# A change to a kernel

A Trainium2 kernel in Tile. Each change is traced through the code before it is run; then its result is given, and at the end why.

## The inputs

From the reference program:

~~~python
kernel_name = 'mk_seq_postln_d1_jaxref_r4_9f0d09'
~~~

The reference program's inputs, by name, type and shape:

~~~text
L0_attn_query: float32 [16, 512, 256]
L0_attn_wq: float32 [256, 256]
L0_attn_wk: float32 [256, 256]
L0_attn_wv: float32 [256, 256]
L0_attn_wo: float32 [256, 256]
L0_attn_Aq: float32 [256, 8]
L0_attn_Bq: float32 [8, 256]
L0_attn_Av: float32 [256, 8]
L0_attn_Bv: float32 [8, 256]
L0_ffn_W_exp: float32 [256, 1024]
L0_ffn_b_exp: float32 [1024]
L0_ffn_up_weights: float32 [10, 512, 2, 2]
L0_ffn_up_bias: float32 [1024]
L0_ffn_down_weights: float32 [10, 512, 2, 2]
L0_ffn_W_con: float32 [1024, 256]
L0_ffn_b_con: float32 [256]
L0_ffn_down_bias: float32 [256]
~~~

## The kernel

This version passes the check below.

~~~python
from collections import deque
from contextlib import ExitStack
import numpy as np
import concourse.bass as bass
import concourse.tile as tile
from concourse import mybir
from concourse.masks import make_identity
from concourse._compat import with_exitstack
F32 = mybir.dt.float32
BF16 = mybir.dt.bfloat16
AF = mybir.ActivationFunctionType
ALU = mybir.AluOpType
PSUM = bass.MemoryType.PSUM
P = 128
NH = 16
DH = 16
HG = 32
NG = P // HG
NS = 10
NSP = 7
LN_EPS = 1e-5
MASKED = -float(2**30)
HUGE = 3.0e38
LORA_SCALE = 32.0 / 8.0
QK_SCALE = 1.0 / DH**0.5
BEHIND = 3
@with_exitstack
def decoder_layer(
    ctx: ExitStack,
    tc: tile.TileContext,
    x: bass.AP,
    xT: bass.AP,
    wq: bass.AP,
    wk: bass.AP,
    wv: bass.AP,
    wo: bass.AP,
    lora_in: bass.AP,
    wexpT: bass.AP,
    coef: bass.AP,
    up_bias: bass.AP,
    wcon: bass.AP,
    biases: bass.AP,
    rope: bass.AP,
    paths: bass.AP,
    out: bass.AP,
):
    nc = tc.nc
    B, T, D = x.shape
    NT = T // P
    NC = D // P
    DHID = wcon.shape[0]
    NHC = DHID // P
    DA = D + 1
    NQ = NC * 2
    const = ctx.enter_context(tc.tile_pool(name="const", bufs=1))
    small = ctx.enter_context(tc.tile_pool(name="small", bufs=2))
    ring2 = ctx.enter_context(tc.tile_pool(name="ring2", bufs=2))
    zpool = ctx.enter_context(tc.tile_pool(name="z", bufs=3))
    ppool = ctx.enter_context(tc.tile_pool(name="probs", bufs=3))
    hpool = ctx.enter_context(tc.tile_pool(name="hid", bufs=1))
    dram = ctx.enter_context(tc.tile_pool(name="dram", bufs=4, space=bass.MemoryType.DRAM))
    ps_w = ctx.enter_context(tc.tile_pool(name="ps_w", bufs=3, space=PSUM))
    ps_a = ctx.enter_context(tc.tile_pool(name="ps_a", bufs=1, space=PSUM))
    ps_b = ctx.enter_context(tc.tile_pool(name="ps_b", bufs=1, space=PSUM))
    ps_pv = ctx.enter_context(tc.tile_pool(name="ps_pv", bufs=1, space=PSUM))
    def bank(name, shape):
        return ps_w.tile(shape, F32, tag="w", name=name)
    wqk = const.tile([P, NC, 2 * D], F32, name="wqk")
    wv_sb = const.tile([P, NC, D], F32, name="wv_sb")
    wo_sb = const.tile([P, NC, D], F32, name="wo_sb")
    rope_sb = const.tile([P, 2, T], F32, name="rope_sb")
    lora = const.tile([8, 4, D], F32, name="lora")
    nc.scalar.dma_start(wqk[:, :, 0:D], wq.rearrange("(c p) e -> p c e", p=P))
    nc.sync.dma_start(lora, lora_in)
    xTs, zs = {}, {}
    def load_xT(b):
        xTs[b] = ring2.tile([P, NC, T], F32, tag="xT", name=f"xT_{b}")
        nc.sync.dma_start(xTs[b], xT[b].rearrange("(c p) t -> p c t", p=P))
    def load_x(b):
        zs[b] = zpool.tile([P, NT, D], F32, tag="z", name=f"z_{b}")
        nc.sync.dma_start(zs[b], x[b].rearrange("(t p) d -> p t d", p=P))
    load_xT(0)
    nc.scalar.dma_start(wqk[:, :, D : 2 * D], wk.rearrange("(c p) e -> p c e", p=P))
    nc.scalar.dma_start(wv_sb, wv.rearrange("(c p) e -> p c e", p=P))
    nc.sync.dma_start(rope_sb, rope)
    early = hpool.tile([P, NHC * T], F32, tag="h", name="early")
    ya = early[:, 0 : NHC * DA].rearrange("p (c d) -> p c d", d=DA)
    nfac = NHC * (2 * P - 2)
    factors = [early[:, NHC * DA : NHC * DA + nfac], None]
    def load_factors(side):
        nc.scalar.dma_start(factors[side], paths[:, side, :])
    coefs = const.tile([P, 2, NS - NSP, NHC, 2], F32, name="coefs")
    ubias = const.tile([P, NHC], F32, name="ubias")
    wdn = const.tile([P, NHC, D], F32, name="wdn")
    bias2 = const.tile([P, 2, D], F32, name="bias2")
    yb = const.tile([P, NHC * DA], F32, name="yb")
    wup = yb[:, 0 : NC * DHID].rearrange("p (c e) -> p c e", c=NC)
    factors[1] = yb[:, 0:nfac]
    def load_more(n):
        if n == 0:
            load_factors(0)
        elif n == 1:
            nc.scalar.dma_start(ya, wexpT.rearrange("(c p) d -> p c d", p=P))
        elif n == 2:
            nc.scalar.dma_start(wdn, wcon.rearrange("(c p) d -> p c d", p=P))
            nc.scalar.dma_start(coefs, coef)
        elif n == 3:
            load_factors(1)
        else:
            nc.scalar.dma_start(ubias, up_bias)
            nc.scalar.dma_start(wo_sb, wo.rearrange("(c p) e -> p c e", p=P))
            nc.scalar.dma_start(bias2, biases.partition_broadcast(P))
    hbias = const.tile([P, NHC], F32, name="hbias")
    causal = const.tile([P, T], F32, name="causal")
    nc.vector.memset(causal, 0.0)
    nc.gpsimd.affine_select(
        out=causal[:, T - P : T],
        in_=causal[:, T - P : T],
        pattern=[[-1, P]],
        compare_op=ALU.is_ge,
        fill=MASKED,
        base=0,
        channel_multiplier=1,
    )
    junk = const.tile([P, T], BF16, name="junk")
    ones_row = const.tile([NG, T], F32, name="ones_row")
    nc.vector.memset(ones_row, 1.0)
    ident = const.tile([P, P], F32, name="ident")
    make_identity(nc, ident)
    power = const.tile([P, NT], F32, name="power")
    nc.gpsimd.memset(power, -0.5)
    lead = const.tile([P, 1], F32, name="lead")
    rest = const.tile([P, 1], F32, name="rest")
    odd = const.tile([P, 1], F32, name="odd")
    for ap, most, some, rows in ((lead, 0.0, 1.0, 1), (rest, 1.0, 0.0, 1), (odd, 1.0, 0.0, DH)):
        nc.gpsimd.memset(ap, most)
        for g in range(NG):
            nc.gpsimd.memset(ap[HG * g : HG * g + rows, :], some)
    warm = const.tile([P, 1], F32, name="warm")
    nc.scalar.activation(warm, power[:, 0:1], AF.Exp)
    for n, w_sb in ((0, wqk), (2, wv_sb)):
        for c in range(NC):
            pl = bank(f"pl_{n}_{c}", [P, D])
            nc.tensor.matmul(
                pl, lora[:, n, c * P : (c + 1) * P], lora[:, n + 1, :], start=True, stop=True
            )
            nc.vector.scalar_tensor_tensor(
                w_sb[:, c, 0:D], pl, LORA_SCALE, w_sb[:, c, 0:D], ALU.mult, ALU.add
            )
    NR = 3
    qz, kz, vaugs, mxs = [], [], [], []
    for r in range(NR):
        qz.append([const.tile([P, 2, T], F32, name=f"qz{r}_{c}") for c in range(NC)])
        kz.append([const.tile([P, 2, T], F32, name=f"kz{r}_{c}") for c in range(NC)])
    for r in range(2):
        vaugs.append(const.tile([P, NT, NH // 2, 2 * HG + 2], F32, name=f"vaug{r}"))
    for c in range(NC):
        mxs.append(const.tile([P, 2, NG, NT], F32, name=f"mx{c}"))
    def slots(ap, first, count):
        return ap.rearrange("(g i) t -> g i t", i=HG)[:, first : first + count, :]
    for r in range(2):
        nc.gpsimd.memset(vaugs[r], 1.0)
    def block(side, r):
        at = NHC * ((2 << r) - 2)
        return factors[side][:, at : at + NHC * (2 << r)]
    def multiply_paths(side, r):
        m = 1 << r
        if side == 0:
            cur = block(side, r).rearrange("p (c two m) -> p c two m", c=NHC, two=2)
            prev = block(side, r - 1).rearrange("p (c o m) -> p c o m", c=NHC, o=1)
            prev = prev.to_broadcast([P, NHC, 2, m])
        else:
            cur = block(side, r).rearrange("p (c m two) -> p c m two", c=NHC, two=2)
            prev = block(side, r - 1).rearrange("p (c m o) -> p c m o", c=NHC, o=1)
            prev = prev.to_broadcast([P, NHC, m, 2])
        nc.vector.tensor_tensor(cur, cur, prev, ALU.mult)
    def within_chunk(side, c, y, cols):
        pb = bank(f"fold_{side}_{c}", [P, cols])
        nc.tensor.matmul(
            pb, block(side, NSP - 1)[:, c * P : (c + 1) * P], y[:, c, :], start=True, stop=True
        )
        nc.scalar.copy(y[:, c, :], pb)
    def across_chunks(side, s, c, y, cols):
        pair = (c, c ^ (1 << (s - NSP)))
        parts = {}
        def begin():
            for one, other in (pair, pair[::-1]):
                t = small.tile([P, cols], F32, tag="cross", name=f"x_{side}_{s}_{one}", bufs=4)
                nc.scalar.activation(
                    t, y[:, other, :], AF.Identity, scale=coefs[:, side, s - NSP, one, 1:2]
                )
                parts[one] = t
        def rest():
            for one in pair:
                nc.vector.scalar_tensor_tensor(
                    y[:, one, :], y[:, one, :], coefs[:, side, s - NSP, one, 0:1], parts[one],
                    ALU.mult, ALU.add,
                )
        return begin, rest
    def across_by_products(side, s, c, y, cols):
        pair = (c, c ^ (1 << (s - NSP)))
        parts = {}
        def begin():
            for one in pair:
                d = small.tile([P, 2, P], F32, tag="diag", name=f"d_{side}_{s}_{one}", bufs=4)
                for i in range(2):
                    nc.scalar.activation(
                        d[:, i, :],
                        ident,
                        AF.Identity,
                        scale=coefs[:, side, s - NSP, one, i : i + 1],
                    )
                parts[one] = d
        def rest():
            for one, other in (pair, pair[::-1]):
                ps = bank(f"pd_{side}_{s}_{one}", [P, cols])
                for i, chunk in enumerate((one, other)):
                    nc.tensor.matmul(
                        ps, parts[one][:, i, :], y[:, chunk, :], start=(i == 0), stop=(i == 1)
                    )
                parts["ps", one] = ps
            for one in pair:
                nc.scalar.copy(y[:, one, :], parts["ps", one])
        return begin, rest
    def all_across(side, y, cols):
        stages = range(NSP, NS) if side == 0 else range(NS - 1, NSP - 1, -1)
        for s in stages:
            for c in range(NHC):
                if not c & (1 << (s - NSP)):
                    by = across_by_products if side == 0 else across_chunks
                    yield by(side, s, c, y, cols)
    def mixed(one, two):
        one, two = list(one), list(two)
        keyed = [((i + 0.5) / len(q), n, t) for n, q in enumerate((one, two)) for i, t in enumerate(q)]
        return [t for _, _, t in sorted(keyed, key=lambda k: k[:2])]
    def up_done(d, half):
        pt = bank(f"ptw_{d}_{half}", [P, 4, P])
        for n in range(4):
            nc.tensor.transpose(pt[:, n, :], ya[:, 4 * half + n, d * P : (d + 1) * P], ident)
        nc.vector.tensor_copy(
            wup[:, d, half * 4 * P : (half + 1) * 4 * P],
            pt.rearrange("p n q -> p (n q)"),
        )
    def idle():
        pass
    def all_within(side, y, cols):
        for r in range(1, NSP):
            yield idle, lambda r=r: multiply_paths(side, r)
        for c in range(NHC):
            yield idle, lambda c=c: within_chunk(side, c, y, cols)
    def fold_tasks():
        def up():
            yield from all_across(0, ya, DA)
            yield idle, lambda: nc.vector.tensor_add(
                hbias, ya[:, :, D : D + 1].rearrange("p c o -> p (c o)"), ubias
            )
            yield idle, lambda: nc.vector.tensor_add(
                bias2[:, 0, :], bias2[:, 0, :], bias2[:, 1, :]
            )
        def down():
            yield from all_across(1, wdn, D)
            yield from all_within(1, wdn, D)
        last = [
            (idle, lambda d=d, half=half: up_done(d, half))
            for d in range(NC)
            for half in range(2)
        ]
        return list(all_within(0, ya, DA)), mixed(down(), up()) + last
    def project(b, side, c):
        pq = bank(f"pqk_{b}_{side}_{c}", [P, T])
        e = side * D + c * P
        for d in range(NC):
            nc.tensor.matmul(
                pq, wqk[:, d, e : e + P], xTs[b][:, d, :], start=(d == 0), stop=(d == NC - 1)
            )
        own = (qz, kz)[side][b % NR][c][:, 0, :]
        if side == 0 and b == 1:
            nc.scalar.mul(own, pq, QK_SCALE)
        elif side == 0:
            nc.vector.tensor_scalar(own, pq, QK_SCALE, None, ALU.mult)
        elif b < 2:
            nc.scalar.copy(own, pq)
        else:
            nc.vector.tensor_copy(own, pq)
        swap = ring2.tile([P, T], F32, tag="swap", name=f"swap_{b}_{side}_{c}", bufs=4)
        for e in range(2):
            nc.sync.dma_start(
                swap.rearrange("(i two) t -> i two t", two=2)[:, e, :],
                own.rearrange("(i two) t -> i two t", two=2)[:, 1 - e, :],
            )
        return swap
    def turn(b, side, c, step):
        swap = state["pr", b, side, c]
        z = (qz, kz)[side][b % NR][c]
        engine = nc.vector if b == 0 and c == 0 else nc.gpsimd
        if step == 0:
            engine.tensor_tensor(z[:, 0, :], z[:, 0, :], rope_sb[:, 0, :], ALU.mult)
            return
        if step == 1:
            engine.tensor_tensor(swap, swap, rope_sb[:, 1, :], ALU.mult)
            return
        engine.tensor_tensor(z[:, 0, :], z[:, 0, :], swap, ALU.add)
    def part(b, side, c, step):
        z = (qz, kz)[side][b % NR][c]
        if step == 1:
            nc.sync.dma_start(
                slots(z[:, 0, :], DH, 1), ones_row.rearrange("g (o t) -> g o t", o=1)
            )
        elif side == 0:
            nc.scalar.activation(z[:, 1, :], z[:, 0, :], AF.Identity, scale=rest)
        else:
            nc.scalar.activation(z[:, 1, :], z[:, 0, :], AF.Identity, scale=odd, bias=lead)
    def project_v(b, t):
        pv = bank(f"pvv_{b}_{t}", [P, D])
        for d in range(NC):
            nc.tensor.matmul(
                pv,
                xTs[b][:, d, t * P : (t + 1) * P],
                wv_sb[:, d, :],
                start=(d == 0),
                stop=(d == NC - 1),
            )
        nc.scalar.copy(
            vaugs[b % 2][:, t, :, 1 : 1 + 2 * HG].rearrange("p g (h i e) -> p g h i e", h=2, e=2)[
                :, :, :, :, 0
            ],
            pv.rearrange("p (g h i) -> p g h i", h=2, i=DH),
        )
    PER_QUAD = 5
    SLOTS = (((0, 0),), ((0, 1),), ((1, 0), (3, 0)), ((1, 1), (3, 1)))
    GROUPS = ((0,), (1, 3), (2,))
    def width(block):
        return T - block * P
    def largest(b, c, par, placed):
        q, k_ = qz[b % NR][c], kz[b % NR][c]
        mms, later = [], []
        for block, pair, ps, at in placed:
            n, t = width(block), NT - 1 - block
            for i in range(2):
                g = 2 * pair + i
                rows = slice(HG * g, HG * g + (HG if par else DH))
                mms.append(
                    lambda i=i, rows=rows, at=at, n=n, t=t, ps=ps: nc.tensor.matmul(
                        ps[:, i, at : at + n],
                        q[rows, par, t * P : n],
                        k_[rows, par, 0:n],
                        start=True,
                        stop=True,
                    )
                )
                later.append(
                    lambda i=i, at=at, n=n, t=t, g=g, ps=ps: nc.vector.tensor_tensor_reduce(
                        out=junk[:, 0:n],
                        in0=ps[:, i, at : at + n],
                        in1=causal[:, T - n : T],
                        scale=-1.0,
                        scalar=HUGE,
                        op0=ALU.add,
                        op1=ALU.min,
                        accum_out=mxs[c][:, par, g, t : t + 1],
                    )
                )
        return mms, lambda: [f() for f in later]
    def place_largest(b, c):
        pt = bank(f"ptm_{b}_{c}", [HG, P])
        nc.tensor.transpose(pt, mxs[c].rearrange("p e g t -> p (e g t)"), ident)
        mT = ring2.tile([HG, P], F32, tag="mT", name=f"mT_{b}_{c}")
        nc.scalar.copy(mT, pt)
        rows = dram.tile([HG, P], F32, tag="rows", name=f"rows_{b}_{c}")
        nc.sync.dma_start(rows, mT)
        of = rows.rearrange("(e g t) q -> e g (t q)", e=2, t=NT)
        q = qz[b % NR][c]
        for par, first in ((0, DH), (1, 0)):
            row = slots(q[:, par, :], first, 1)
            nc.sync.dma_start(row.rearrange("g o t -> g (o t)"), of[par])
    state = {}
    def weights(b, c, par, placed):
        qt, kt = qz[b % NR][c], kz[b % NR][c]
        group = placed[0][0]
        key = ("pT", b, c, par, group)
        if key not in state:
            state[key] = ppool.tile(
                [P, NG, T], F32, tag="pT", name=f"pT_{b}_{c}_{par}_{group}"
            )
        pT = state[key]
        mms = []
        for block, pair, ps, at in placed:
            n = width(block)
            for i in range(2):
                g = 2 * pair + i
                rows = slice(HG * g, HG * g + (HG if par else DH + 1))
                mms.append(
                    lambda i=i, rows=rows, at=at, n=n, k=block, ps=ps: nc.tensor.matmul(
                        ps[:, i, at : at + n],
                        kt[rows, par, k * P : (k + 1) * P],
                        qt[rows, par, k * P : T],
                        start=True,
                        stop=True,
                    )
                )
        def after():
            for pair in range(2):
                mine = [(block, ps, at) for block, r, ps, at in placed if r == pair]
                if not mine:
                    continue
                n = sum(width(block) for block, _, _ in mine)
                ps, at = mine[0][1:]
                heads = slice(2 * pair, 2 * pair + 2)
                nc.scalar.activation(pT[:, heads, 0:n], ps[:, :, at : at + n], AF.Exp)
                at = 0
                for block, _, _ in mine:
                    diag = pT[:, heads, at : at + P]
                    nc.gpsimd.affine_select(
                        out=diag,
                        in_=diag,
                        pattern=[[0, 2], [1, P]],
                        compare_op=ALU.is_ge,
                        fill=0.0,
                        base=0,
                        channel_multiplier=-1,
                    )
                    at += width(block)
        return mms, after
    def weigh(b, c, par, group):
        pT = state.pop(("pT", b, c, par, group))
        if group == 0:
            state["po"] = ps_pv.tile([P, T], F32, tag="pv", name=f"po_{b}_{c}_{par}")
        po = state["po"]
        at = 0
        for k in GROUPS[group]:
            n = width(k)
            for g in range(NG):
                first = 0 if par else HG + 1
                nc.tensor.matmul(
                    po[HG * g : HG * (g + 1), k * P : T],
                    vaugs[b % 2][:, k, NG * c + g, first : first + HG],
                    pT[:, g, at : at + n],
                    start=(k == 0),
                    stop=(group == 2),
                )
            at += n
        if group == 2:
            normalize_heads(b, c, par, po)
    def rows_of(ap, e):
        return ap.rearrange("(i two) t -> i two t", two=2)[:, e, :]
    def normalize_heads(b, c, par, po):
        x = ring2.tile([P, T], F32, tag=f"x{par}", name=f"x_{b}_{c}_{par}", bufs=1 if par else 3)
        nc.scalar.copy(x, po)
        if par == 0:
            sums = ring2.tile([P, T], F32, tag="sums", name=f"sums_{b}_{c}")
            state["heads", b, c] = x, sums
            nc.sync.dma_start(rows_of(sums, 0), rows_of(x, 1))
        else:
            even, sums = state["heads", b, c]
            nc.sync.dma_start(rows_of(sums, 1), rows_of(x, 0))
            nc.sync.dma_start(rows_of(even, 1), rows_of(x, 1))
    def normalize(b, c, t):
        x, sums = state["heads", b, c]
        ts = slice(t * P, (t + 1) * P)
        nc.vector.reciprocal(sums[:, ts], sums[:, ts])
        nc.vector.tensor_tensor(x[:, ts], x[:, ts], sums[:, ts], ALU.mult)
    def project_out(b, t):
        pw = bank(f"pwo_{b}_{t}", [P, D])
        for c in range(NC):
            nc.tensor.matmul(
                pw,
                state["heads", b, c][0][:, t * P : (t + 1) * P],
                wo_sb[:, c, :],
                start=(c == 0),
                stop=(c == NC - 1),
            )
        z = zs[b]
        nc.vector.tensor_add(z[:, t, :], pw, z[:, t, :])
        stats_of(1, b, t)
    def stats_of(which, b, t):
        if t == 0:
            state["stats", which, b] = small.tile(
                [P, NT, 2], F32, tag=f"stats{which}", name=f"stats{which}_{b}"
            )
        bn = small.tile([P, nc.vector.BN_STATS_DIM], F32, tag="bn", name=f"bn{which}_{b}_{t}")
        nc.vector.bn_stats(bn, zs[b][:, t, :])
        nc.vector.bn_aggr(state["stats", which, b][:, t, :], bn)
    def spread(which, b, t0=0, t1=NT):
        stats = state["stats", which, b]
        if t0 == 0:
            state["norm", which, b] = small.tile(
                [P, 3, NT], F32, tag="norm", name=f"norm{which}_{b}"
            )
        norm = state["norm", which, b]
        ts = slice(t0, t1)
        nc.vector.tensor_scalar(norm[:, 0, ts], stats[:, ts, 1], LN_EPS, None, ALU.add)
        nc.gpsimd.tensor_tensor(norm[:, 1, ts], norm[:, 0, ts], power[:, ts], ALU.pow)
    def offset(which, b, t0=0, t1=NT):
        stats, norm = state["stats", which, b], state["norm", which, b]
        ts = slice(t0, t1)
        nc.vector.scalar_tensor_tensor(
            norm[:, 2, ts], stats[:, ts, 0], -1.0, norm[:, 1, ts], ALU.mult, ALU.mult
        )
    def centre(which, b, t0=0, t1=NT):
        norm = state["norm", which, b]
        for t in range(t0, t1):
            nc.scalar.activation(
                zs[b][:, t, :],
                zs[b][:, t, :],
                AF.Identity,
                bias=norm[:, 2, t : t + 1],
                scale=norm[:, 1, t : t + 1],
            )
    def turn_x1(b, c):
        if c == 0:
            state["x1T", b] = ring2.tile([P, NC, T], F32, tag="x1T", name=f"x1T_{b}", bufs=1)
        pt = bank(f"pt1_{b}_{c}", [P, NT, P])
        for t in range(NT):
            nc.tensor.transpose(pt[:, t, :], zs[b][:, t, c * P : (c + 1) * P], ident)
        nc.vector.tensor_copy(
            state["x1T", b][:, c, :], pt.rearrange("p t q -> p (t q)")
        )
        if c == NC - 1:
            nc.gpsimd.tensor_tensor(
                zs[b],
                zs[b],
                bias2[:, 0:1, :].to_broadcast([P, NT, D]),
                ALU.add,
            )
    def hidden(b, hc, fused=False):
        if hc == 0:
            state["h", b] = hpool.tile([P, NHC, T], F32, tag="h", name=f"h_{b}")
        ph = bank(f"ph_{b}_{hc}", [P, T])
        for c in range(NC):
            nc.tensor.matmul(
                ph,
                wup[:, c, hc * P : (hc + 1) * P],
                state["x1T", b][:, c, :],
                start=(c == 0),
                stop=(c == NC - 1),
            )
        h = state["h", b][:, hc, :]
        if fused:
            nc.scalar.activation(h, ph, AF.Gelu, bias=hbias[:, hc : hc + 1])
        elif hc % 4 == 0:
            nc.vector.tensor_copy(h, ph)
        else:
            nc.scalar.copy(h, ph)
    def gelus(b, count=NHC):
        h = state["h", b]
        for hc in range(count):
            nc.scalar.activation(
                h[:, hc, :], h[:, hc, :], AF.Gelu, bias=hbias[:, hc : hc + 1]
            )
    def contract(b, t, half):
        if half == 0:
            state["py"] = bank(f"py_{b}_{t}", [P, D])
        py = state["py"]
        for hc in range(half * NHC // 2, (half + 1) * NHC // 2):
            nc.tensor.matmul(
                py,
                state["h", b][:, hc, t * P : (t + 1) * P],
                wdn[:, hc, :],
                start=(hc == 0),
                stop=(hc == NHC - 1),
            )
        if half == 1:
            nc.vector.tensor_add(zs[b][:, t, :], py, zs[b][:, t, :])
            stats_of(2, b, t)
    def store(b):
        nc.sync.dma_start(out[b].rearrange("(t p) d -> p t d", p=P), zs[b])
    def finish_tile(b, t):
        spread(2, b, t, t + 1)
        offset(2, b, t, t + 1)
        centre(2, b, t, t + 1)
        nc.sync.dma_start(out[b, t * P : (t + 1) * P, :], zs[b][:, t, :])
    per = PER_QUAD * NQ
    behind = PER_QUAD * BEHIND
    end = B * per + behind
    last = end + 8
    head = 2
    others = {s: [] for s in range(-head, last)}
    holes = {}
    chains = [(c, side) for c in range(NC) for side in range(2)]
    def add(s, f, *args):
        others[s].append(lambda: f(*args))
    def start_projection(b, side, c):
        state["pr", b, side, c] = project(b, side, c)
    for c, side in chains:
        start_projection(0, side, c)
    for c, side in chains:
        for step in range(3):
            add(0 if c and side == 0 else c - head, turn, 0, side, c, step)
    for c, side in chains:
        for step in range(1 + side):
            add(5 if step else 4 if c else -head, part, 0, side, c, step)
    for t in range(NT):
        add((-2, -1, 0, 0)[t], project_v, 0, t)
    for n, at in enumerate((-1, 4, 6, 9, 12)):
        add(at, load_more, n)
    for b in range(B):
        s = b * per
        if b > 0:
            at = {1: (-16, -11, -13, -9), B - 1: (-1, 10, 10, 14)}.get(b, (-3, -1, 4, 14))
            for t in range(NT):
                add(s + at[t], project_v, b, t)
        if b + 1 < B:
            add(s - head * (b == 0), load_xT, b + 1)
            at = {0: (2, 5, 7, 10), 1: (3, 6, 8, 11)}.get(b, (10, 10, 10, 10))
            for i, (c, side) in enumerate(chains):
                holes.setdefault(s + at[i], []).append(
                    lambda b=b, side=side, c=c: start_projection(b + 1, side, c)
                )
                turning = s + max(at[0] + 1 + 3 * i, at[i] + 1)
                for step in range(3):
                    add(turning + step, turn, b + 1, side, c, step)
                for step in range(1 + side):
                    add(turning + (6 if i == 3 else 4) + step, part, b + 1, side, c, step)
        add(s + 9, load_x, b)
        add(s + 11, place_largest, b, 0)
        add(s + 21, place_largest, b, 1)
        for c in range(NC if b + 1 < B else 1):
            for t in range(NT):
                at = (27, 28, 29, 31) if c == 0 else (36, 37, 39, 40)
                add(s + (at[t] if b + 1 < B else 29 + t), normalize, b, c, t)
        if b + 1 < B:
            for t in range(NT):
                add(s + 41 + t // 2, project_out, b, t)
            add(s + 42, spread, 1, b)
            add(s + 43, offset, 1, b)
            add(s + 44, centre, 1, b)
            for c in range(NC):
                add(s + 45 + (b + 2 == B), turn_x1, b, c)
        if b + 2 < B:
            for hc in range(NHC):
                add(s + 46 + hc // 2, hidden, b, hc)
            holes.setdefault(s + 50, []).insert(0, lambda b=b: gelus(b))
            for t in range(NT):
                for half in range(2):
                    at = (11, 12, 13, 15, 16, 18, 20, 23)[2 * t + half]
                    if b + 3 == B and t == NT - 1:
                        at = (23, 25)[half]
                    add(s + 40 + at, contract, b, t, half)
            add(s + 63 + 2 * (b + 3 == B), spread, 2, b)
            add(s + 66, offset, 2, b)
            add(s + 68, centre, 2, b)
            add(s + 68, store, b)
    y, z = B - 2, B - 1
    edge = B * per
    for hc, at in enumerate((7, 8, 9)):
        add(edge + at, hidden, y, hc)
    add(edge + 10, gelus, y, 3)
    for hc, at in ((3, 10), (4, 10), (5, 10), (6, 11), (7, 11)):
        add(edge + at, hidden, y, hc, True)
    add(end - 3, contract, y, 0, 0)
    add(end - 1, contract, y, 0, 1)
    add(end + 2, contract, y, 1, 0)
    add(end + 2, contract, y, 1, 1)
    for t in range(NT):
        add(end + 2, normalize, z, NC - 1, t)
    add(end + 2, contract, y, 2, 0)
    for t in range(NT + 1):
        if t < NT:
            add(end + 3, project_out, z, t)
            add(end + 3, spread, 1, z, t, t + 1)
        if t > 0:
            add(end + 3, offset, 1, z, t - 1, t)
            add(end + 3, centre, 1, z, t - 1, t)
    add(end + 3, contract, y, 2, 1)
    add(end + 3, contract, y, 3, 0)
    for c in range(NC):
        add(end + 5, turn_x1, z, c)
    add(end + 5, contract, y, 3, 1)
    for hc in range(NHC):
        add(end + 5, hidden, z, hc, True)
    add(end + 5, spread, 2, y)
    add(end + 6, offset, 2, y)
    add(end + 6, centre, 2, y)
    add(end + 6, store, y)
    for t in range(NT):
        for half in range(2):
            add(end + 7, contract, z, t, half)
        add(end + 7, finish_tile, z, t)
    first, second = fold_tasks()
    fold = first + second
    tasks_at = dict(zip(range(2, behind), (0, 1, 2, 3, 4, 4, 5, 5, 5, 6, 9, 11, 14)))
    for s in range(behind, 2 * per + 5):
        tasks_at[s] = len(first) + -(-len(second) * (s - behind + 1) // (2 * per + 5 - behind))
    ahead = 0
    given = 0
    due = deque()
    def quad_of(s):
        n, u = divmod(s, PER_QUAD)
        return (n // NQ, n % NQ // 2, n % 2), u
    def place(blocks, ps, at=0):
        placed = []
        for block, pair in blocks:
            placed.append((block, pair, ps, at))
            at += width(block)
        return placed
    for s in range(-head, last):
        m, e = s, s - behind
        kinds = [
            (fn, *quad_of(n))
            for fn, n in ((weights, e), (largest, m))
            if 0 <= n < B * per
        ]
        parts = []
        step = 2
        if kinds and not (len(kinds) == 1 and kinds[0][2] % 2):
            u = kinds[0][2]
            pair0 = ps_b.tile([P, 2, T], F32, tag="b", name=f"pb_{s}")
            pair1 = ps_a.tile([P, 2, T], F32, tag="a", name=f"pa_{s}")
            if len(kinds) == 1:
                fn, quad, u = kinds[0]
                for r, ps in enumerate((pair0, pair1)):
                    parts.append(fn(*quad, place([(k, r) for k in GROUPS[u // 2]], ps)))
            elif u == PER_QUAD - 1:
                step = 4
                for i, (fn, quad, _) in enumerate(kinds):
                    parts.append(
                        fn(*quad, [(2, r, ps, i * 2 * P) for r, ps in enumerate((pair0, pair1))])
                    )
            else:
                for i, (fn, quad, _) in enumerate(kinds):
                    blocks = [(k, (r + i) % 2) for k, r in SLOTS[u]]
                    parts.append(fn(*quad, place(blocks, (pair0, pair1)[i])))
            if kinds[0][0] is weights and (u % 2 if len(kinds) == 2 and u < 4 else True):
                due.append((s, (*kinds[0][1], u // 2)))
        for i in range(0, max([len(p[0]) for p in parts], default=0), step):
            for p in parts:
                for f in p[0][i : i + step]:
                    f()
        for p in parts:
            p[1]()
        while due and due[0][0] < (s if m < B * per else s - 1):
            weigh(*due.popleft()[1])
        for f in others[s]:
            f()
        for f in holes.get(s, ()):
            f()
        to = 0 if s < 2 else tasks_at.get(s, len(fold))
        while given < min(to, len(fold)):
            while ahead < min(given + 3, len(fold)):
                fold[ahead][0]()
                ahead += 1
            fold[given][1]()
            given += 1
def butterfly_coefficients(w, transposed):
    n = 2 * w.shape[1]
    laid = []
    for s in range(NSP, w.shape[0]):
        bit, pair = pairs_of(n, s)
        other = w[s, pair, 1 - bit, bit] if transposed else w[s, pair, bit, 1 - bit]
        laid.append(np.stack([w[s, pair, bit, bit], other], axis=-1))
    laid = np.stack(laid).reshape(-1, n // P, P, 2)
    return np.ascontiguousarray(laid.transpose(2, 0, 1, 3))
def pairs_of(n, s):
    unit = np.arange(n)
    stride = 1 << s
    return (unit >> s) & 1, (unit // (2 * stride)) * stride + unit % stride
def path_coefficients(w, transposed):
    n = 2 * w.shape[1]
    laid = []
    for r in range(NSP):
        s = NSP - 1 - r if transposed else r
        k = np.arange(P)[:, None, None]
        c = np.arange(n // P)[None, :, None]
        m = np.arange(2 << r)[None, None, :]
        if transposed:
            unit = (k & ((2 << s) - 1)) | ((m >> 1) << (s + 1))
            into = m & 1
        else:
            unit = (k >> s << s) | (m & ((1 << s) - 1))
            into = m >> s
        bit, pair = pairs_of(n, s)
        at = c * P + unit
        here = (k >> s) & 1 | 0 * at
        into = into | 0 * at
        laid.append((w[s, pair[at], here, into] if transposed else w[s, pair[at], into, here]))
    return np.concatenate([a.reshape(P, -1) for a in laid], axis=1)
def rope_table(length):
    i = np.arange(0, DH, 2, dtype=np.float32) / np.float32(DH)
    theta = np.arange(length, dtype=np.float32)[:, None] / np.float32(10000.0) ** i[None, :]
    cos, sin = np.cos(theta), np.sin(theta)
    table = np.stack([np.stack([cos, cos], -1), np.stack([-sin, sin], -1)], axis=1)
    table = table.reshape(length, 2, DH).astype(np.float32).transpose(2, 1, 0)
    return np.tile(table, (P // DH, 1, 1))
def kernel(**inputs):
    import concourse.bacc as bacc
    from concourse.bass_utils import run_bass_kernel_spmd
    given = {k: np.asarray(v) for k, v in inputs.items()}
    attn = {k[len("L0_attn_") :]: v for k, v in given.items() if k.startswith("L0_attn_")}
    ffn = {k[len("L0_ffn_") :]: v for k, v in given.items() if k.startswith("L0_ffn_")}
    x = attn["query"]
    by_pair = np.arange(x.shape[-1]).reshape(-1, 2, DH)[:, ::-1].reshape(-1)
    by_dim = np.arange(x.shape[-1]).reshape(-1, 2, DH).transpose(0, 2, 1).reshape(-1)
    feeds = {
        "x": x,
        "xT": x.transpose(0, 2, 1),
        "wq": attn["wq"],
        "wk": attn["wk"],
        "wv": attn["wv"][:, by_pair],
        "wo": attn["wo"][by_dim],
        "lora": np.stack([attn["Aq"].T, attn["Bq"], attn["Av"].T, attn["Bv"][:, by_pair]], axis=1),
        "wexpT": np.concatenate([ffn["W_exp"].T, ffn["b_exp"][:, None]], axis=1),
        "coef": np.stack(
            [
                butterfly_coefficients(ffn["up_weights"], False),
                butterfly_coefficients(ffn["down_weights"], True),
            ],
            axis=1,
        ),
        "up_bias": ffn["up_bias"].reshape(-1, P).T,
        "wcon": ffn["W_con"],
        "biases": np.stack([ffn["b_con"], ffn["down_bias"]]),
        "rope": rope_table(x.shape[1]),
        "paths": np.stack(
            [path_coefficients(ffn["up_weights"], False), path_coefficients(ffn["down_weights"], True)],
            axis=1,
        ),
    }
    nc = bacc.Bacc("TRN2", target_bir_lowering=False, num_devices=1)
    arrays, args = {}, []
    for name, a in feeds.items():
        a = np.ascontiguousarray(a)
        arrays[f"in_{name}"] = a
        args.append(
            nc.dram_tensor(
                f"in_{name}", a.shape, mybir.dt.from_np(a.dtype), kind="ExternalInput"
            ).ap()
        )
    out = nc.dram_tensor("out_y", x.shape, F32, kind="ExternalOutput").ap()
    E = mybir.EngineType
    with tile.TileContext(nc) as tc, tc.manual_schedule(
        engines={E.PE, E.DVE, E.Activation, E.Pool, E.SP}
    ):
        decoder_layer(tc, *args, out)
    r = run_bass_kernel_spmd(nc, [arrays], core_ids=[0])
    return r.results[0]["out_y"]
~~~

## The check

Each version is built for the chip and then run in the instruction-level simulator with its race detector on. The run must end, and the outputs must be finite and agree with the reference within bounds. A version can fail by a data race, a semaphore race, a deadlock, NaN or inf, wrong values, a read of memory that it has not written, or a refusal by the build. The simulator fills memory that was never written with NaN and refuses most reads of bytes that still belong to an earlier tile. Tile gives a tile its slot at its first write; tiles of one tag take their slots in the order in which the code first writes them, while other ready work may be reordered; a deadlock over slots is found when the kernel is built. The race detector takes semaphore waits and drains, with what follows from them, as order. Queue order serves between TensorE's matmuls and transposes, except in the row-tile case below; on another engine it does not order a compute instruction's write after an earlier compute instruction's read, whatever the distance. It also counts as data races, when nothing orders them, two engines on one PSUM bank and 32-partition quadrant, reads included; two matmuls from different row tiles of one tiling mode into one bank and quadrant; and two Pool instructions in which different Q7 cores both read or both write the same 16 partitions, the cores being counted from each operand's start partition. A wait on an engine's compute instruction covers its earlier compute instructions. Most reads of SBUF or PSUM bytes last written under another tensor's name are refused, padding included.

## Change 1, to the kernel above

~~~diff
--- before.py
+++ after.py
@@ -327,7 +327,7 @@
             pv.rearrange("p (g h i) -> p g h i", h=2, i=DH),
         )
     PER_QUAD = 5
-    SLOTS = (((0, 0),), ((0, 1),), ((1, 0), (3, 0)), ((1, 1), (3, 1)))
+    SLOTS = (((0, 0),), ((0, 1),), ((1, 0), (3, 0)), ((1, 1), (3, 1)), ((2, 0), (2, 1)))
     GROUPS = ((0,), (1, 3), (2,))
     def width(block):
         return T - block * P
@@ -399,6 +399,25 @@
                     )
                 )
         def after():
+            def select(diag, heads):
+                nc.gpsimd.affine_select(
+                    out=diag,
+                    in_=diag,
+                    pattern=[[0, heads], [1, P]],
+                    compare_op=ALU.is_ge,
+                    fill=0.0,
+                    base=0,
+                    channel_multiplier=-1,
+                )
+            if len(placed) == 2 and placed[0][1] != placed[1][1] and placed[0][2] is placed[1][2]:
+                n = width(placed[0][0])
+                nc.scalar.activation(
+                    pT[:, :, 0:n].rearrange("p (r i) n -> p i r n", r=2),
+                    placed[0][2].rearrange("p i (r n) -> p i r n", r=2),
+                    AF.Exp,
+                )
+                select(pT[:, :, 0:P], NG)
+                return
             for pair in range(2):
                 mine = [(block, ps, at) for block, r, ps, at in placed if r == pair]
                 if not mine:
@@ -409,16 +428,7 @@
                 nc.scalar.activation(pT[:, heads, 0:n], ps[:, :, at : at + n], AF.Exp)
                 at = 0
                 for block, _, _ in mine:
-                    diag = pT[:, heads, at : at + P]
-                    nc.gpsimd.affine_select(
-                        out=diag,
-                        in_=diag,
-                        pattern=[[0, 2], [1, P]],
-                        compare_op=ALU.is_ge,
-                        fill=0.0,
-                        base=0,
-                        channel_multiplier=-1,
-                    )
+                    select(pT[:, heads, at : at + P], 2)
                     at += width(block)
         return mms, after
     def weigh(b, c, par, group):
@@ -701,7 +711,6 @@
             if 0 <= n < B * per
         ]
         parts = []
-        step = 2
         if kinds and not (len(kinds) == 1 and kinds[0][2] % 2):
             u = kinds[0][2]
             pair0 = ps_b.tile([P, 2, T], F32, tag="b", name=f"pb_{s}")
@@ -710,21 +719,15 @@
                 fn, quad, u = kinds[0]
                 for r, ps in enumerate((pair0, pair1)):
                     parts.append(fn(*quad, place([(k, r) for k in GROUPS[u // 2]], ps)))
-            elif u == PER_QUAD - 1:
-                step = 4
-                for i, (fn, quad, _) in enumerate(kinds):
-                    parts.append(
-                        fn(*quad, [(2, r, ps, i * 2 * P) for r, ps in enumerate((pair0, pair1))])
-                    )
             else:
                 for i, (fn, quad, _) in enumerate(kinds):
                     blocks = [(k, (r + i) % 2) for k, r in SLOTS[u]]
                     parts.append(fn(*quad, place(blocks, (pair0, pair1)[i])))
             if kinds[0][0] is weights and (u % 2 if len(kinds) == 2 and u < 4 else True):
                 due.append((s, (*kinds[0][1], u // 2)))
-        for i in range(0, max([len(p[0]) for p in parts], default=0), step):
+        for i in range(0, max([len(p[0]) for p in parts], default=0), 2):
             for p in parts:
-                for f in p[0][i : i + step]:
+                for f in p[0][i : i + 2]:
                     f()
         for p in parts:
             p[1]()
~~~

### Trace

1. The diff, hunk by hunk.
- `SLOTS` gains entry 4, `((2, 0), (2, 1))`: block 2, both pairs.
- `after` in `weights` gains the helper `select` and a branch with one Exp from a whole PSUM tile into all four heads of `pT`, then one `affine_select` over `NG` heads.
- The old `affine_select` becomes `select(..., 2)` with the same arguments.
- `step = 2` is removed.
- The branch `u == PER_QUAD - 1` is removed, so u = 4 with two kinds goes through `SLOTS[4]` and `place`, on `pair0` (`ps_b`) and `pair1` (`ps_a`).
- The matmul interleave is fixed at 2 per part.

2. Shapes. `place_largest` transposes `mxs[c]`, of 2·NG·NT columns, into `[HG, P]`, so 8·NT = 32, NT = 4 and T = 512. `pair0` and `pair1` are `[P, 2, 512]` fp32: index i is one 2 KiB bank, two banks per tile. PSUM use is unchanged, 3 + 2 + 2 + 1 = 8 banks. `width(2)` = 256. `behind` = 15 is a multiple of 5, so both kinds have the same u.

3. When the changed path runs. Two kinds exist for 15 ≤ s < B·per; the first u = 4 among them is s = 19 (e = 4, m = 19), the last is s = B·per − 1. With one kind, each part has its own tile and one pair, so `placed[0][1] != placed[1][1]` fails for group (1, 3) and `len(placed) == 2` fails for the others. For u = 2, 3 `SLOTS` holds the same pair twice. The new branch is therefore taken only at u = 4 with two kinds.

4. Placement at s = 19.
- Old: both kinds used pair r on tile r; `weights` at column 0, `largest` at column 256. Each bank held the outputs of one head g only.
- New, i = 0 (`weights`): blocks (2, 0), (2, 1), placed as (2, 0, pair0, 0) and (2, 1, pair0, 256).
- New, i = 1 (`largest`): `(r + i) % 2` gives (2, 1), (2, 0), placed as (2, 1, pair1, 0) and (2, 0, pair1, 256).

5. Row tiles of these matmuls. `g = 2 * pair + i` and `rows = slice(HG * g, ...)`, with 16, 17 or 32 rows. The operands start at partition 32g. The Trainium skill, "TensorE: Matmul & The Clock Gate", states that the row of the tile position follows the operands' start partition, and that such small-K matmuls in distinct row groups run concurrently. Each output `ps[:, i, at : at + n]` has 128 partitions, so it covers all four quadrants of bank i.

6. Issue order on TensorE at s = 19, two per part:
- W g0 → pair0 bank 0, columns 0:256, row tile 0
- W g1 → pair0 bank 1, 0:256, row tile 32
- L g2 → pair1 bank 0, 0:256, row tile 64
- L g3 → pair1 bank 1, 0:256, row tile 96
- W g2 → pair0 bank 0, 256:512, row tile 64
- W g3 → pair0 bank 1, 256:512, row tile 96
- L g0 → pair1 bank 0, 256:512, row tile 0
- L g1 → pair1 bank 1, 256:512, row tile 32

Does one bank now take writes from two row tiles? It does: pair0 bank 0 gets row tile 0 and then row tile 64, and the other three banks get two row tiles likewise. All have K ≤ 32 and M = 128, one tiling mode.

7. What orders W g0 and W g2? Both are TensorE instructions into the same live tile, at disjoint columns. No other engine touches pair0 between them, since `p[1]()` runs after the whole matmul loop. Tile gives two TensorE instructions queue order only, and the check does not accept queue order across row tiles. The Trainium skill, "PSUM — Partial Sum Buffer", states that different row tiles cannot access one bank at the same time, that software must synchronise them, and that disjoint addresses in a bank and quadrant still collide.

8. Could the matmuls in between give the order? L g2 uses row tile 64 and stands ahead of W g2, and W g0 started three instructions before it. On the chip that spacing may often separate the writes, but no semaphore wait or drain that covers W g0 lies there. Could a wait of L g2 cover W g0? L g2 first writes `pa_19` and waits for the release of the earlier `ps_a` tile, that is for the readers of step 18 and the matmuls before them, all earlier than W g0. W g2 reads `kz`, `qz`, written steps earlier, by instructions that do not follow W g0. No wait follows from W g0's completion, so the pair is unordered.

9. Does the passing code hold such a pair, which would contradict the rule? For u = 0, 1 each bank takes one matmul. For u = 2, 3, blocks 1 and 3 (384 + 128 columns) share a bank with the same pair, so the same g. Old u = 4 had W g0 and L g0 in pair0 bank 0, both row tile 0. Between steps the bank passes through readers and their semaphores. The layout that kept one row tile per bank is exactly what the removed branch supplied, and the conflict is new.

10. The new Exp. Input `p i (r n) -> p i r n` with r = 2 has shape [128, 2, 2, 256]: element (i, r) is bank i, columns 256r onward, head g = 2r + i. Output `p (r i) n -> p i r n` on `pT[:, :, 0:256]` puts (i, r) at head 2r + i. The heads match, and all 512 columns of both banks are written by the four W matmuls. The second `start=True` in a bank clears bits, not data, and nothing accumulates. ScalarE may read PSUM, and each operand has three free dimensions.

11. `select(pT[:, :, 0:P], NG)` has `pattern=[[0, 4], [1, 128]]`, matching [128, 4, 128], on SBUF from partition 0. It follows the Exp through a tracked dependency. `weigh` for group 2 reads `pT[:, g, 0:256]` for g = 0..3, all written; the `due` condition is unchanged.

12. Readers. pair0 is now read by ScalarE alone and pair1 by VectorE alone; `largest` reads `ps[:, i, at : at + n]` with the `at` and g that were written, so `mxs` gets all four g for t = 1. No tag or size changes, and the readers of `pair0` and `pair1` are still issued in their own step, ahead of the next step's matmuls, so no slot cycle appears.

13. Weighing. Indices, values and allocation hold up. The one fault is steps 6 to 8: two row tiles writing one PSUM bank and quadrant with only queue order between them, first at s = 19 and again at every u = 4 step with two kinds, on every schedule. The forecast is a data race reported as a PSUM bank conflict between W g0 and W g2; the residual doubt is whether the intervening row-tile-64 matmul is credited as order.

Verdict before the run: it fails with a data race (chance of passing: 12 in 100).

### Result

The version failed with a data race.

~~~text
PsumBankConflict: PSUM bank conflict (core 0): PE WRITE(pb_19_583) and the earlier PE WRITE(pb_19_583) both use PSUM bank 5, partitions 0-31, and nothing orders them: the earlier instruction is PE instruction #130 and engine PE is only synchronized with PE instructions through #129. PSUM collision: two Tensor Engine matmuls from different row tiles (stationary operands at SBUF partitions 0 and 64, tiling mode 32x128) write the same PSUM bank quadrant (partitions 0-127 and 0-127) without ordering. The PE array runs different row tiles of one tiling mode concurrently; on trn2 this is NRT error 1004 (PSUM_COLLISION) at 4 or more fp32 columns per matmul and silently wrong sums at 1-2 columns.
Prior Instruction I-586 :  PE Matmult wait:S[Activation_49]>=57 out=[dt.float32@pb_19_583_set:[[1024, 128], [1, 256]]] in=[dt.float32@qz0_0_155_set+256:[[1024, 17], [1, 256]], dt.float32@kz0_0_157_set+256:[[1024, 17], [1, 128]]] start_tensor_calc=True stop_tensor_calc=True tile_size=(32, 128) tile_position=(0, 0) 
Current Instruction I-590 :  PE Matmult out=[dt.float32@pb_19_583_set+256:[[1024, 128], [1, 256]]] in=[dt.float32@qz0_0_155_set+65792:[[1024, 17], [1, 256]], dt.float32@kz0_0_157_set+65792:[[1024, 17], [1, 128]]] start_tensor_calc=True stop_tensor_calc=True tile_size=(32, 128) tile_position=(64, 0) 
~~~

## Trying a fix

Steps 6 to 8 found it: I-586 is W g0 at tile_position (0, 0), I-590 is W g2 at (64, 0), both in pb_19_583, bank 5, with PE synchronized only through #129. Repair: one row tile per bank, with four banks in one tensor to keep the single Exp.

~~~diff
--- before.py
+++ after.py
@@ -61,6 +61,5 @@
     dram = ctx.enter_context(tc.tile_pool(name="dram", bufs=4, space=bass.MemoryType.DRAM))
     ps_w = ctx.enter_context(tc.tile_pool(name="ps_w", bufs=3, space=PSUM))
-    ps_a = ctx.enter_context(tc.tile_pool(name="ps_a", bufs=1, space=PSUM))
-    ps_b = ctx.enter_context(tc.tile_pool(name="ps_b", bufs=1, space=PSUM))
+    ps_ab = ctx.enter_context(tc.tile_pool(name="ps_ab", bufs=1, space=PSUM))
     ps_pv = ctx.enter_context(tc.tile_pool(name="ps_pv", bufs=1, space=PSUM))
     def bank(name, shape):
@@ -410,10 +409,8 @@
                     channel_multiplier=-1,
                 )
-            if len(placed) == 2 and placed[0][1] != placed[1][1] and placed[0][2] is placed[1][2]:
-                n = width(placed[0][0])
+            if len(placed) == 2 and placed[0][1] != placed[1][1]:
+                n, at = width(placed[0][0]), placed[0][3]
                 nc.scalar.activation(
-                    pT[:, :, 0:n].rearrange("p (r i) n -> p i r n", r=2),
-                    placed[0][2].rearrange("p i (r n) -> p i r n", r=2),
-                    AF.Exp,
+                    pT[:, :, 0:n], state["banks"][:, :, at : at + n], AF.Exp
                 )
                 select(pT[:, :, 0:P], NG)
@@ -714,6 +711,7 @@
         if kinds and not (len(kinds) == 1 and kinds[0][2] % 2):
             u = kinds[0][2]
-            pair0 = ps_b.tile([P, 2, T], F32, tag="b", name=f"pb_{s}")
-            pair1 = ps_a.tile([P, 2, T], F32, tag="a", name=f"pa_{s}")
+            banks = ps_ab.tile([P, NG, T], F32, tag="ab", name=f"pab_{s}")
+            state["banks"] = banks
+            pair0, pair1 = banks[:, 0:2, :], banks[:, 2:4, :]
             if len(kinds) == 1:
                 fn, quad, u = kinds[0]
@@ -722,6 +720,12 @@
             else:
                 for i, (fn, quad, _) in enumerate(kinds):
-                    blocks = [(k, (r + i) % 2) for k, r in SLOTS[u]]
-                    parts.append(fn(*quad, place(blocks, (pair0, pair1)[i])))
+                    if u == PER_QUAD - 1:
+                        placed = [
+                            (k, r, (pair0, pair1)[r], i * width(k)) for k, r in SLOTS[u]
+                        ]
+                    else:
+                        blocks = [(k, (r + i) % 2) for k, r in SLOTS[u]]
+                        placed = place(blocks, (pair0, pair1)[i])
+                    parts.append(fn(*quad, placed))
             if kinds[0][0] is weights and (u % 2 if len(kinds) == 2 and u < 4 else True):
                 due.append((s, (*kinds[0][1], u // 2)))
~~~

At u = 4 bank g now holds W g at columns 0:256 and L g at 256:512, both row tile 32g, so queue order serves. One Exp reads 0:256 of all four banks into heads 0 to 3. PSUM stays at 3 + 4 + 1 = 8 banks. The new risk is the shared tensor: ScalarE and VectorE read the same banks, which Tile orders, and each step waits for all earlier readers, all issued before, so no cycle is expected. Chance of passing: 88 in 100.

The patched version passed the check.

The run passed and confirms that the build accepts the four-bank tile; the patched version was not run on a chip. The patch cures the fault: each bank now has one row tile per step, while the single Exp and the four-head `select` stay. It gives up separate banks for the two kinds at u = 4, where Tile orders Exp and reductions, and the separate release of `pair0` and `pair1` in every step that takes them.

## Why change 1 failed

The rule comes from the message and the Trainium skill, "PSUM — Partial Sum Buffer", which agree: different row tiles of one tiling mode may not write one bank and quadrant at once, and software must order them. An overlap would harm a chip too, with error 1004 at 256 columns; how often this pair would overlap there was not measured. Before the change, the branch `u == PER_QUAD - 1` protected these matmuls by keeping pair r on tile r.

The trace in hindsight. The forecast was right. Steps 6 and 7 decided it. One count is false: step 8 says that W g0 started three instructions before W g2, but in step 6's list it stands four before; three is the number between them. The conclusion of step 8 does not rest on it. The result settles the doubt of step 13: the intervening row-tile-64 matmul was not credited as order. The four-head `select` of step 11 stays in the patched version and passed with it. The Exp of step 10, which rearranged two banks, was replaced by one over four banks, so no passing run tests its form.

To carry over. When a change repacks small-K matmul outputs among PSUM tiles, list for each bank the start partition of every writer's operands. Writes from two row tiles of one tiling mode into one bank and quadrant need a semaphore wait or a drain that orders them, or separate banks or quadrants, or one row tile for both, even at disjoint columns.
